# Node statistics phase: buffer rotation deepened from two sets to three, with the group loop and semaphore targets rewritten

A Trainium2 kernel in raw Bass, reviewed for correctness before it was run.

## The reference

~~~python
import numpy as np
import jax
import jax.numpy as jnp
def _softmax(x, axis=-1):
    return jax.nn.softmax(x, axis=axis)
def _gelu(x):
    return jax.nn.gelu(x, approximate=True)
def _silu(x):
    return jax.nn.silu(x)
def _sigmoid(x):
    return jax.nn.sigmoid(x)
def _layernorm(x, axis=-1, eps=1e-05):
    m = jnp.mean(x, axis=axis, keepdims=True)
    v = jnp.var(x, axis=axis, keepdims=True)
    return (x - m) / jnp.sqrt(v + eps)
def _scatter_add(tgt, idx, src, axis=0):
    return tgt.at[idx].add(src)
def _segment_sum(src, seg, n):
    return jax.ops.segment_sum(src, seg, n)
kernel_name = 'mk_gnn_preln_d2_gnn_r32_1fde11'
def setup_inputs(seed: int=0):
    np.random.seed(seed)
    _w = jnp.asarray
    def _rec_inputs():
        import jax
        import jax.numpy as jnp
        _gk = jax.random.key(seed)
        x = -8.776e-05 + 1 * jax.random.normal(jax.random.fold_in(_gk, 1), (50000, 128), jnp.float32)
        src = jax.random.randint(jax.random.fold_in(_gk, 2), (25000,), 0, 50000, jnp.int32)
        dst = jax.random.randint(jax.random.fold_in(_gk, 3), (25000,), 0, 50000, jnp.int32)
        _o = jnp.argsort(dst, stable=True)
        src = src[_o]
        dst = dst[_o]
        edge_type_4 = jax.random.randint(jax.random.fold_in(_gk, 13), (25000,), 0, 4, jnp.int32)
        node_type_3 = jax.random.randint(jax.random.fold_in(_gk, 14), (50000,), 0, 3, jnp.int32)
        return (x, src, dst, edge_type_4, node_type_3)
    x, src, dst, edge_type_4, node_type_3 = _rec_inputs()
    def _L0_gnn_setup():
        import jax, jax.numpy as jnp
        import numpy as np
        import math
        N, E, D, T, R, H = (1250, 20000, 128, 3, 4, 8)
        DK = D // H
        def _hgt_forward(node_inp, node_type, edge_index, edge_type, Wk, bk, Wq, bq, Wv, bv, Wa, ba, rel_pri, rel_att, rel_msg, skip, ln_g, ln_b):
            n = node_inp.shape[0]
            out_dim = Wk.shape[2]
            n_heads, d_k = (rel_att.shape[1], rel_att.shape[2])
            sqrt_dk = math.sqrt(d_k)
            rng = jnp.arange(n)
            def type_proj(W, b):
                all_t = jnp.einsum('ni,tio->tno', node_inp, W) + b[:, None, :]
                return all_t[node_type, rng]
            k = type_proj(Wk, bk)
            q = type_proj(Wq, bq)
            v = type_proj(Wv, bv)
            src, dst = (edge_index[0], edge_index[1])
            q_e = q[dst].reshape(-1, n_heads, d_k)
            k_e = k[src].reshape(-1, n_heads, d_k)
            v_e = v[src].reshape(-1, n_heads, d_k)
            k_rot = jnp.zeros_like(k_e)
            msg = jnp.zeros_like(v_e)
            n_rel = rel_att.shape[0]
            for r in range(n_rel):
                m = (edge_type == r)[:, None, None]
                k_rot = k_rot + jnp.where(m, jnp.einsum('ehd,hdf->ehf', k_e, rel_att[r]), 0.0)
                msg = msg + jnp.where(m, jnp.einsum('ehd,hdf->ehf', v_e, rel_msg[r]), 0.0)
            att = (q_e * k_rot).sum(-1) * rel_pri[edge_type] / sqrt_dk
            seg_max = jax.ops.segment_max(att, dst, num_segments=n)
            seg_max = jnp.where(jnp.isfinite(seg_max), seg_max, 0.0)
            ex = jnp.exp(att - seg_max[dst])
            denom = jax.ops.segment_sum(ex, dst, num_segments=n)[dst] + 1e-16
            alpha = ex / denom
            out_e = (msg * alpha[:, :, None]).reshape(-1, out_dim)
            aggr = jax.ops.segment_sum(out_e, dst, num_segments=n)
            h = jax.nn.gelu(aggr, approximate=False)
            trans_all = jnp.einsum('no,top->tnp', h, Wa) + ba[:, None, :]
            trans = trans_all[node_type, rng]
            a = jax.nn.sigmoid(skip)[node_type][:, None]
            res = trans * a + node_inp * (1.0 - a)
            mu = res.mean(-1, keepdims=True)
            var = ((res - mu) ** 2).mean(-1, keepdims=True)
            normed = (res - mu) * jax.lax.rsqrt(var + 1e-05)
            return normed * ln_g[node_type] + ln_b[node_type]
        key = jax.random.key(seed)
        ks = jax.random.split(key, 16)
        glorot = lambda k, shape, fan: jax.random.normal(k, shape, jnp.float32) * math.sqrt(2.0 / fan)
        inp = {'node_inp': jax.random.normal(ks[0], (N, D), jnp.float32), 'node_type': jax.random.randint(ks[1], (N,), 0, T), 'edge_index': jax.random.randint(ks[2], (2, E), 0, N), 'edge_type': jax.random.randint(ks[3], (E,), 0, R), 'Wk': glorot(ks[4], (T, D, D), 2 * D), 'bk': jnp.zeros((T, D), jnp.float32), 'Wq': glorot(ks[5], (T, D, D), 2 * D), 'bq': jnp.zeros((T, D), jnp.float32), 'Wv': glorot(ks[6], (T, D, D), 2 * D), 'bv': jnp.zeros((T, D), jnp.float32), 'Wa': glorot(ks[7], (T, D, D), 2 * D), 'ba': jnp.zeros((T, D), jnp.float32), 'rel_pri': jnp.ones((R, H), jnp.float32), 'rel_att': glorot(ks[8], (R, H, DK, DK), 2 * DK), 'rel_msg': glorot(ks[9], (R, H, DK, DK), 2 * DK), 'skip': jnp.ones((T,), jnp.float32), 'ln_g': jnp.ones((T, D), jnp.float32), 'ln_b': jnp.zeros((T, D), jnp.float32)}
        return inp
    _L0_gnn_all = _L0_gnn_setup()
    _L0_gnn_in = {k: v for k, v in _L0_gnn_all.items() if k in ('Wk', 'bk', 'Wq', 'bq', 'Wv', 'bv', 'Wa', 'ba', 'rel_pri', 'rel_att', 'rel_msg', 'skip', 'ln_g', 'ln_b')}
    del _L0_gnn_all
    def _L1_gnn_setup():
        import jax, jax.numpy as jnp
        import numpy as np
        N_NODES = 3125
        N_EDGES = 50000
        IN_FEATS = 128
        N_HIDDEN = 128
        def _graph_conv(h, src, dst, W, b):
            n = h.shape[0]
            ones = jnp.ones(src.shape[0], dtype=h.dtype)
            out_deg = jnp.clip(jax.ops.segment_sum(ones, src, num_segments=n), 1.0)
            in_deg = jnp.clip(jax.ops.segment_sum(ones, dst, num_segments=n), 1.0)
            h = h * jax.lax.rsqrt(out_deg)[:, None]
            agg = jax.ops.segment_sum(h[src], dst, num_segments=n)
            agg = agg * jax.lax.rsqrt(in_deg)[:, None]
            return jax.nn.relu(agg @ W + b)
        key = jax.random.key(seed)
        ks = jax.random.split(key, 8)
        features = jax.random.normal(ks[0], (N_NODES, IN_FEATS), dtype=jnp.float32)
        src = jax.random.randint(ks[1], (N_EDGES,), 0, N_NODES, dtype=jnp.int64)
        dst = jax.random.randint(ks[2], (N_EDGES,), 0, N_NODES, dtype=jnp.int64)
        W1 = jax.random.normal(ks[3], (IN_FEATS, N_HIDDEN), dtype=jnp.float32) / np.sqrt(IN_FEATS)
        b1 = jnp.zeros((N_HIDDEN,), dtype=jnp.float32)
        W2 = jax.random.normal(ks[4], (N_HIDDEN, N_HIDDEN), dtype=jnp.float32) / np.sqrt(N_HIDDEN)
        b2 = jnp.zeros((N_HIDDEN,), dtype=jnp.float32)
        return {'features': features, 'W1': W1, 'b1': b1, 'W2': W2, 'b2': b2, 'src': src, 'dst': dst}
    _L1_gnn_all = _L1_gnn_setup()
    _L1_gnn_in = {k: v for k, v in _L1_gnn_all.items() if k in ('W1', 'b1', 'W2', 'b2')}
    del _L1_gnn_all
    return {'x': x, 'src': src, 'dst': dst, 'edge_type_4': edge_type_4, 'node_type_3': node_type_3, 'L0_gnn_Wk': _L0_gnn_in['Wk'], 'L0_gnn_bk': _L0_gnn_in['bk'], 'L0_gnn_Wq': _L0_gnn_in['Wq'], 'L0_gnn_bq': _L0_gnn_in['bq'], 'L0_gnn_Wv': _L0_gnn_in['Wv'], 'L0_gnn_bv': _L0_gnn_in['bv'], 'L0_gnn_Wa': _L0_gnn_in['Wa'], 'L0_gnn_ba': _L0_gnn_in['ba'], 'L0_gnn_rel_pri': _L0_gnn_in['rel_pri'], 'L0_gnn_rel_att': _L0_gnn_in['rel_att'], 'L0_gnn_rel_msg': _L0_gnn_in['rel_msg'], 'L0_gnn_skip': _L0_gnn_in['skip'], 'L0_gnn_ln_g': _L0_gnn_in['ln_g'], 'L0_gnn_ln_b': _L0_gnn_in['ln_b'], 'L1_gnn_W1': _L1_gnn_in['W1'], 'L1_gnn_b1': _L1_gnn_in['b1'], 'L1_gnn_W2': _L1_gnn_in['W2'], 'L1_gnn_b2': _L1_gnn_in['b2']}
def reference(x, src, dst, edge_type_4, node_type_3, L0_gnn_Wk, L0_gnn_bk, L0_gnn_Wq, L0_gnn_bq, L0_gnn_Wv, L0_gnn_bv, L0_gnn_Wa, L0_gnn_ba, L0_gnn_rel_pri, L0_gnn_rel_att, L0_gnn_rel_msg, L0_gnn_skip, L0_gnn_ln_g, L0_gnn_ln_b, L1_gnn_W1, L1_gnn_b1, L1_gnn_W2, L1_gnn_b2):
    import jax
    import jax.numpy as jnp
    def _L0_gnn_ref(node_inp, node_type, edge_index, edge_type, Wk, bk, Wq, bq, Wv, bv, Wa, ba, rel_pri, rel_att, rel_msg, skip, ln_g, ln_b):
        import jax, jax.numpy as jnp
        import numpy as np
        import math
        N, E, D, T, R, H = (1250, 20000, 128, 3, 4, 8)
        DK = D // H
        def _hgt_forward(node_inp, node_type, edge_index, edge_type, Wk, bk, Wq, bq, Wv, bv, Wa, ba, rel_pri, rel_att, rel_msg, skip, ln_g, ln_b):
            n = node_inp.shape[0]
            out_dim = Wk.shape[2]
            n_heads, d_k = (rel_att.shape[1], rel_att.shape[2])
            sqrt_dk = math.sqrt(d_k)
            rng = jnp.arange(n)
            def type_proj(W, b):
                all_t = jnp.einsum('ni,tio->tno', node_inp, W) + b[:, None, :]
                return all_t[node_type, rng]
            k = type_proj(Wk, bk)
            q = type_proj(Wq, bq)
            v = type_proj(Wv, bv)
            src, dst = (edge_index[0], edge_index[1])
            q_e = q[dst].reshape(-1, n_heads, d_k)
            k_e = k[src].reshape(-1, n_heads, d_k)
            v_e = v[src].reshape(-1, n_heads, d_k)
            k_rot = jnp.zeros_like(k_e)
            msg = jnp.zeros_like(v_e)
            n_rel = rel_att.shape[0]
            for r in range(n_rel):
                m = (edge_type == r)[:, None, None]
                k_rot = k_rot + jnp.where(m, jnp.einsum('ehd,hdf->ehf', k_e, rel_att[r]), 0.0)
                msg = msg + jnp.where(m, jnp.einsum('ehd,hdf->ehf', v_e, rel_msg[r]), 0.0)
            att = (q_e * k_rot).sum(-1) * rel_pri[edge_type] / sqrt_dk
            seg_max = jax.ops.segment_max(att, dst, num_segments=n)
            seg_max = jnp.where(jnp.isfinite(seg_max), seg_max, 0.0)
            ex = jnp.exp(att - seg_max[dst])
            denom = jax.ops.segment_sum(ex, dst, num_segments=n)[dst] + 1e-16
            alpha = ex / denom
            out_e = (msg * alpha[:, :, None]).reshape(-1, out_dim)
            aggr = jax.ops.segment_sum(out_e, dst, num_segments=n)
            h = jax.nn.gelu(aggr, approximate=False)
            trans_all = jnp.einsum('no,top->tnp', h, Wa) + ba[:, None, :]
            trans = trans_all[node_type, rng]
            a = jax.nn.sigmoid(skip)[node_type][:, None]
            res = trans * a + node_inp * (1.0 - a)
            mu = res.mean(-1, keepdims=True)
            var = ((res - mu) ** 2).mean(-1, keepdims=True)
            normed = (res - mu) * jax.lax.rsqrt(var + 1e-05)
            return normed * ln_g[node_type] + ln_b[node_type]
        return _hgt_forward(node_inp, node_type, edge_index, edge_type, Wk, bk, Wq, bq, Wv, bv, Wa, ba, rel_pri, rel_att, rel_msg, skip, ln_g, ln_b)
    def _L1_gnn_ref(features, W1, b1, W2, b2, src, dst):
        import jax, jax.numpy as jnp
        import numpy as np
        N_NODES = 3125
        N_EDGES = 50000
        IN_FEATS = 128
        N_HIDDEN = 128
        def _graph_conv(h, src, dst, W, b):
            n = h.shape[0]
            ones = jnp.ones(src.shape[0], dtype=h.dtype)
            out_deg = jnp.clip(jax.ops.segment_sum(ones, src, num_segments=n), 1.0)
            in_deg = jnp.clip(jax.ops.segment_sum(ones, dst, num_segments=n), 1.0)
            h = h * jax.lax.rsqrt(out_deg)[:, None]
            agg = jax.ops.segment_sum(h[src], dst, num_segments=n)
            agg = agg * jax.lax.rsqrt(in_deg)[:, None]
            return jax.nn.relu(agg @ W + b)
        h = _graph_conv(features, src, dst, W1, b1)
        h = _graph_conv(h, src, dst, W2, b2)
        return h
    edge_index = jnp.stack([src, dst])
    h = jnp.maximum(_layernorm(x, axis=-1), 0.0)
    x = x + _L0_gnn_ref(h, node_type_3, edge_index, edge_type_4, L0_gnn_Wk, L0_gnn_bk, L0_gnn_Wq, L0_gnn_bq, L0_gnn_Wv, L0_gnn_bv, L0_gnn_Wa, L0_gnn_ba, L0_gnn_rel_pri, L0_gnn_rel_att, L0_gnn_rel_msg, L0_gnn_skip, L0_gnn_ln_g, L0_gnn_ln_b)
    h = jnp.maximum(_layernorm(x, axis=-1), 0.0)
    x = x + _L1_gnn_ref(h, L1_gnn_W1, L1_gnn_b1, L1_gnn_W2, L1_gnn_b2, src, dst)
    return x
_drawn_inputs = setup_inputs
def setup_inputs(seed=0):
    import zlib
    import numpy as np
    out = dict(_drawn_inputs(seed))
    spreads = {'L0_gnn_bk': (0.0, 0.8),
     'L0_gnn_bq': (0.0, 0.8),
     'L0_gnn_bv': (0.0, 0.1),
     'L0_gnn_ba': (0.0, 0.1),
     'L0_gnn_rel_pri': (1.0, 0.6),
     'L0_gnn_skip': (1.0, 0.2),
     'L0_gnn_ln_g': (1.0, 0.2),
     'L0_gnn_ln_b': (0.0, 0.1),
     'L1_gnn_b1': (0.0, 0.471),
     'L1_gnn_b2': (0.0, 0.1)}
    factors = {}
    for name, (base, spread) in spreads.items():
        noise = np.random.default_rng([zlib.crc32(name.encode()), seed]).standard_normal(out[name].shape)
        drawn = base * np.exp(spread * noise) if base else spread * noise
        out[name] = jnp.asarray(drawn.astype(out[name].dtype))
    for name, factor in factors.items():
        out[name] = (out[name] * factor).astype(out[name].dtype)
    return out
~~~

## The kernel before

This version passed the check below.

Parts that the change does not touch are left out, as marked.

~~~python
from contextlib import ExitStack
import concourse.bass as bass
from concourse import mybir
F32 = mybir.dt.float32
BF16 = mybir.dt.bfloat16
FP16 = mybir.dt.float16
I32 = mybir.dt.int32
ALU = mybir.AluOpType
ACT = mybir.ActivationFunctionType
AX = mybir.AxisListType
P = 128
D = 128
N = 50000
E = 25000
TYPES = 3
RELS = 4
HEADS = 8
DK = D // HEADS
ET = -(-E // P)
EP = ET * P
HALF = ET // 2
U = 4
EG = ET // U
NT = -(-N // P)
NP = NT * P
LO = NT
NG = 17
NGROUPS = NT // NG
GN = NG * P
LASTN = N - (NGROUPS - 1) * GN
LASTFULL = LASTN // NG
LASTREST = LASTN - LASTFULL * NG
TG = 7
TGROUPS = ET // TG
RW = 136
C_RSTD, C_NMR, C_TYPE, C_SO, C_SI, C_IDX = 128, 129, 130, 133, 134, 135
SKIP = 100000
RESET = -1.0e38
EPS = 1e-5
SPLIT = 3
K9 = TYPES * SPLIT
CW = 129
GW = 256
# ... lines 44 to 46 left out
def hgt_then_graphconv(nc, x, src, dst, edge_type, node_type, Wk, bk, Wq, bq, Wv, bv, Wa, ba, rel_pri, rel_att,
                       rel_msg, skip, ln_g, ln_b, W1, b1, W2, b2, out):
    top = ExitStack()
    with top, nc.allow_non_contiguous_dma(reason="small parameter and index lists"):
        def dram(name, shape, dt):
            return nc.dram_tensor(name, shape, dt, kind="Internal").ap()
# ... lines 53 to 65 left out
        def sb_in(ctx):
            return lambda name, shape, dt: ctx.enter_context(nc.sbuf_tensor(name, shape, dt))
        def ps_in(ctx):
            return lambda name, shape, dt: ctx.enter_context(nc.psum_tensor(name, shape, dt))
        def sem_in(ctx):
            return lambda name: ctx.enter_context(nc.semaphore(name))
        def phase_sems(prefix=""):
            held = []
            def take(name):
                held.append(nc.alloc_semaphore(prefix + name))
# ... lines 76 to 104 left out
        count = sb("count", [1, 1], I32)
        def edge_groups(eng, body):
            body(0, True, False)
            with eng.Fori(1, EG - 1) as i:
                body(i, False, False)
            body(EG - 1, False, True)
        def aggregate(st, tmp, mean, var, link):
            nc.vector.tensor_tensor(tmp[:, 0], st[:, :, 1], st[:, :, 4], ALU.add)
            nc.vector.tensor_tensor(tmp[:, 1], st[:, :, 1], st[:, :, 4], ALU.subtract)
# ... lines 114 to 118 left out
        turn = {}
        def settle(eng, name):
            if name not in turn:
                turn[name] = sem(f"turn_{name}")
            eng.sem_inc(turn[name], 1)
        def sort_edges():
            with ExitStack() as ctx:
# ... lines 126 to 140 left out
                K = 7
                with nc.Block() as block:
                    @block.sync
                    def _(sp):
                        sp.dma_start(all_i[:], dst_pad[1:1 + P].partition_broadcast(P)).then_inc(row_in, 16)
                        with sp.Fori(1, ET) as t:
                            sp.wait_ge(row_set, t)
                            settle(sp, "sp")
# ... lines 149 to 158 left out
                    def _(pool):
                        pool.memset(earlier[:], 1.0).then_inc(tri, 1)
                        pool.wait_ge(tri, 1)
                        pool.affine_select(out=earlier[:], in_=earlier[:], compare_op=ALU.is_ge, fill=0.0, base=-1,
                                           pattern=[[-1, P]], channel_multiplier=1).then_inc(tri, 1)
                        with pool.Fori(0, ET) as t:
                            pool.wait_ge(ready, t + 1)
                            settle(pool, "pool")
# ... lines 167 to 172 left out
                    def _(dve):
                        with dve.Fori(0, ET) as t:
                            dve.wait_ge(row_in, t * 16 + 16)
                            dve.tensor_scalar(all_f[:, bass.ds(t * P, P)], all_i[:], 0.5, None, ALU.add).then_inc(row_set, 1)
# ... lines 177 to 179 left out
                        dve.wait_ge(row_set, ET + 1)
                        def tile(t, first):
                            n = [0]
                            def link(ins):
# ... lines 184 to 190 left out
                            link(dve.reduce_sum(rank[:, 1:2], same[:], AX.X))
                            if not first:
                                dve.wait_ge(sent, t * 48)
                            link(dve.scalar_tensor_tensor(place[:], rank[:, 0:1], 1.0, rank[:, 1:2], ALU.add, ALU.add))
# ... lines 195 to 197 left out
                            assert n[0] == K
                        tile(0, True)
                        with dve.Fori(1, ET) as t:
                            tile(t, False)
                clear()
        with ExitStack() as ctx:
            lb, lp = sb_in(ctx), ps_in(ctx)
            ls, clear = phase_sems("list_")
            pad_i = lb("pad_i", [1, 2, P], I32)
            pair_i = lb("pair_i", [P, 2, ET], I32)
            pair_f = lb("pair_f", [P, 2, ET], F32)
            falls = lb("falls", [P, ET], F32)
# ... lines 210 to 216 left out
            summed = ls("summed")
            with nc.Block() as block:
                @block.sync
                def _(sp):
# ... lines 221 to 252 left out
                def _(pe):
                    pe.wait_ge(falls_step, 4)
                    nc.tensor.matmul(total[:], falls_p[:], ones[:], start=True, stop=True).then_inc(summed, 1)
            clear()
        falling = nc.values_load(count[0:1, 0:1], min_val=0, max_val=EP)
        with nc.If(falling > 0):
            sort_edges()
        with ExitStack() as ctx:
            lb, lp = sb_in(ctx), ps_in(ctx)
            ls, clear = phase_sems()
            rows = lb("rows", [HALF, 5, 2, P], I32)
            rowf = lb("rowf", [HALF, 5, 2, P], F32)
            flag = lb("flag", [HALF, 3, 2, P], F32)
            rel_flag = lb("rel_flag", [HALF, RELS, 2, P], BF16)
            cols = lb("cols", [P, 4, ET], F32)
            hilo = lb("hilo", [P, 2, 2, ET], F32)
            hi_i = lb("hi_i", [P, 2, ET], I32)
            iota_i = lb("iota_i", [P, LO], I32)
            iota_h = lb("iota_h", [P, LO], FP16)
            kk_i = lb("kk_i", [P, K9], I32)
            row_i = lb("row_i", [K9, 1], I32)
            rowk = lb("rowk", [K9, 4], F32)
            rowk_i = lb("rowk_i", [K9, 1], I32)
            hot_hi = lb("hot_hi", [P, U, 2, P], BF16)
            hot_lo = lb("hot_lo", [P, U, 2, LO], BF16)
            deg = lb("deg", [P, 2, LO], F32)
            node_f = lb("node_f", [P, LO], F32)
            node_i = lb("node_i", [P, LO], I32)
            cum = lb("cum", [P, LO], F32)
            has = lb("has", [P, LO], F32)
# ... lines 283 to 314 left out
            stored = ls("stored")
            with nc.Block() as block:
                @block.sync
                def _(sp):
# ... lines 319 to 381 left out
                def _(dve):
# ... lines 383 to 417 left out
                    for s, k in ((0, 2), (1, 0)):
                        link(dve.tensor_scalar(hi_i[:, s], cols[:, k], -(LO - 1) / 2.0, 1.0 / LO, ALU.add, ALU.mult))
                        link(dve.tensor_copy(hilo[:, s, 0], hi_i[:, s]))
                        link(dve.scalar_tensor_tensor(hilo[:, s, 1], hilo[:, s, 0], -float(LO), cols[:, k], ALU.mult, ALU.add))
                    def hot(g, first, last):
                        for u in range(U):
                            t = g * U + u
                            if not first:
                                dve.wait_ge(hists, t - U + 1)
                            for s in range(2):
# ... lines 428 to 457 left out
                                link(dve.scalar_tensor_tensor(o[:], p[:, k], rowk[0:rows_n, 2:3], o[:], ALU.mult, ALU.add))
                    dve.wait_ge(hists, ET)
                    for s in range(2):
                        link(dve.tensor_scalar_max(deg[:, s], hist[s][:], 1.0))
                    dve.tensor_scalar_min(has[:], hist[1][:], 1.0).then_inc(vec, 1)
                    n[0] += 1
                    link(dve.tensor_tensor_scan(cum[:], hist[1][:], zero[:], 0.0, ALU.add, ALU.add))
                    dve.sem_inc(tot_ready, 1)
                    dve.wait_ge(offs_ready, 1)
                    link(dve.tensor_scalar(cum[:], cum[:], offs[:], -1.0, ALU.add, ALU.add))
                    link(dve.tensor_tensor(cum[:], cum[:], node_f[:], ALU.subtract))
                    link(dve.tensor_tensor(cum[:], cum[:], has[:], ALU.mult))
                    link(dve.tensor_tensor(at3[:, 2], cum[:], node_f[:], ALU.add))
                    dve.wait_ge(powed, 1)
                    link(dve.reciprocal(power[:], power[:]))
                    link(dve.tensor_tensor(at3[:, 0:2], power[:], power[:], ALU.mult))
                    link(dve.tensor_tensor(at3[:, 0:2], at3[:, 0:2], deg[:], ALU.mult))
                    link(dve.tensor_scalar(at3[:, 0:2], at3[:, 0:2], -0.5, 1.5, ALU.mult, ALU.add))
                    link(dve.tensor_tensor(at3[:, 0:2], at3[:, 0:2], power[:], ALU.mult))
                    dve.sem_inc(deg_ready, 1)
                @block.tensor
                def _(pe):
                    pe.wait_ge(pool_c, 6)
                    pe.wait_ge(flags_ready, 1)
                    for c in range(2):
                        for k, at in enumerate((0, 1, 3, 4)):
                            nc.tensor.transpose(tp[c][:, k], rowf[:, at, c], ident[0:HALF, 0:HALF]).then_inc(tps, 1)
                    def product(g, first, last):
                        for u in range(U):
                            t = g * U + u
                            pe.wait_ge(hots, 4 * t + 4)
                            for s in range(2):
                                m = nc.tensor.matmul(hist[s][:], hot_hi[:, u, s], hot_lo[:, u, s],
                                                     start=first and u == 0, stop=last and u == U - 1)
                            m.then_inc(hists, 1)
                    edge_groups(pe, product)
                    pe.wait_ge(tot_ready, 1)
                    nc.tensor.matmul(offs[:], upper[:], cum[:, LO - 1:LO], start=True, stop=True).then_inc(offs_ready, 1)
            with nc.Block() as block:
                @block.sync
                def _(sp):
                    sp.dma_start(t1[EP:EP + 1], t1d[:]).then_inc(stored, 16)
                    sp.wait_ge(stored, 16 * 8)
            clear()
        def node_groups(eng, body):
            body(0, 0, True, False)
            body(1, 1, True, False)
            with eng.Fori(1, (NGROUPS - 1) // 2) as i:
                body(2 * i, 0, False, False)
                body(2 * i + 1, 1, False, False)
            body(NGROUPS - 1, 0, False, True)
        with ExitStack() as ctx:
            lb = sb_in(ctx)
            ls, clear = phase_sems()
            xr = [lb(f"xr{b}", [P, NG, RW], F32) for b in range(2)]
            ar = [lb(f"ar{b}", [P, 3, NG], F32) for b in range(2)]
            ty = [lb(f"ty{b}", [P, NG], I32) for b in range(2)]
            st = [lb(f"st{b}", [P, NG, 6], F32) for b in range(2)]
            mv = [lb(f"mv{b}", [P, NG], F32) for b in range(2)]
            ve = [lb(f"ve{b}", [P, NG], F32) for b in range(2)]
            mh = lb("mh", [P, NG], F32)
            tmp = lb("tmp", [P, 3, NG], F32)
            half_set = ls("half_set")
            loaded = [ls(f"loaded{b}") for b in range(2)]
            written = [ls(f"written{b}") for b in range(2)]
            stats = ls("stats")
            var_ready = ls("var_ready")
            rstd_ready = ls("rstd_ready")
            row_ready = ls("row_ready")
            pad_set = ls("pad_set")
            with nc.Block() as block:
                @block.sync
                def _(sp):
                    def load(g, b, first, last):
                        if not first:
                            sp.wait_ge(written[b], wr(g, b))
                        if not last:
                            sp.dma_start(xr[b][:, :, 0:D], x[bass.ds(g * GN, GN)].rearrange("(p j) d -> p j d", p=P)).then_inc(loaded[b], 16)
                            sp.dma_start(ty[b][:], node_type[bass.ds(g * GN, GN)].rearrange("(p j) -> p j", p=P)).then_inc(loaded[b], 16)
                        else:
                            sp.wait_ge(pad_set, 1)
                            n0 = g * GN
                            n1 = n0 + LASTFULL * NG
                            sp.dma_start(xr[b][0:LASTFULL, :, 0:D], x[n0:n1].rearrange("(p j) d -> p j d", j=NG)).then_inc(loaded[b], 16)
                            sp.dma_start(xr[b][LASTFULL:LASTFULL + 1, 0:LASTREST, 0:D], x[n1:N].rearrange("(p j) d -> p j d", p=1)).then_inc(loaded[b], 16)
                            sp.dma_start(ty[b][0:LASTFULL], node_type[n0:n1].rearrange("(p j) -> p j", j=NG)).then_inc(loaded[b], 16)
                            sp.dma_start(ty[b][LASTFULL:LASTFULL + 1, 0:LASTREST], node_type[n1:N].rearrange("(p j) -> p j", p=1)).then_inc(loaded[b], 16)
                        sp.dma_start(ar[b][:], attr[:, bass.ds(g * GN, GN)].rearrange("k (p j) -> p k j", p=P)).then_inc(loaded[b], 16)
                    def wr(g, b):
                        return (g - b) * 8
                    node_groups(sp, load)
                @block.scalar
                def _(act):
                    def write(g, b, first, last):
                        act.wait_ge(row_ready, g + 1)
                        act.dma_start(xt[bass.ds(g * GN, GN)].rearrange("(p j) w -> p j w", p=P), xr[b][:]).then_inc(written[b], 16)
                    node_groups(act, write)
                    act.wait_ge(written[0], 16 * (NGROUPS // 2 + 1))
                    act.wait_ge(written[1], 16 * (NGROUPS // 2))
                @block.gpsimd
                def _(pool):
                    pool.memset(mh[:], -0.5).then_inc(half_set, 1)
                    pool.wait_ge(half_set, 1)
                    def rstd(g, b, first, last):
                        pool.wait_ge(var_ready, g + 1)
                        settle(pool, "pool")
                        pool.tensor_tensor(xr[b][:, :, C_RSTD], ve[b][:], mh[:], ALU.pow).then_inc(rstd_ready, 1)
                    node_groups(pool, rstd)
                @block.vector
                def _(dve):
                    def norm(g, b, first, last):
                        if last:
                            dve.wait_ge(written[b], 16 * (g // 2))
                            dve.memset(xr[b][:], 0.0).then_inc(stats, 1)
                            dve.memset(ty[b][:], 0).then_inc(stats, 1)
                            dve.wait_ge(stats, 6 * g + 2)
                            dve.sem_inc(pad_set, 1)
                        s0 = g * 6 + (2 if last else 0)
                        dve.wait_ge(loaded[b], (g - b) * 24 + (16 * 5 if last else 48))
                        for j in range(NG):
                            i = dve.bn_stats(st[b][:, j], xr[b][:, j, 0:D])
                        i.then_inc(stats, 1)
                        dve.wait_ge(stats, s0 + 1)
                        k = [s0 + 1]
                        def link(ins):
                            k[0] += 1
                            ins.then_inc(stats, 1)
                            dve.wait_ge(stats, k[0])
                        aggregate(st[b], tmp, mv[b][:], ve[b][:], link).then_inc(var_ready, 1)
                        dve.tensor_tensor(xr[b][:, :, C_TYPE:C_TYPE + TYPES],
                                          ty[b][:].rearrange("p (j o) -> p j o", o=1).to_broadcast([P, NG, TYPES]),
                                          iota3[:, 0:TYPES].rearrange("p (o t) -> p o t", o=1).to_broadcast([P, NG, TYPES]),
                                          ALU.is_equal).then_inc(stats, 1)
                        dve.tensor_copy(xr[b][:, :, C_SO:C_IDX + 1].rearrange("p j k -> p k j"), ar[b][:]).then_inc(stats, 1)
                        dve.wait_ge(rstd_ready, g + 1)
                        dve.scalar_tensor_tensor(xr[b][:, :, C_NMR], mv[b][:], -1.0, xr[b][:, :, C_RSTD], ALU.mult,
                                                 ALU.mult).then_inc(stats, 1)
                        dve.wait_ge(stats, s0 + 6)
                        dve.sem_inc(row_ready, 1)
                    node_groups(dve, norm)
            clear()
        def rows_phase(edges):
            G, groups = (TG, TGROUPS) if edges else (NG, NGROUPS)
            name = "edge" if edges else "node"
            CB = 1 if edges else 3
            banks = 4
            g_banks = 3 if edges else 4
            cols = 4 * D if edges else CW
            parts = -(-G // CB)
            pairs = -(-G // 2)
            ctx = ExitStack()
            with ctx:
                def lb(n, shape, dt):
                    return ctx.enter_context(nc.sbuf_tensor(f"{name}_{n}", shape, dt))
                def lp(n, shape, dt):
                    return ctx.enter_context(nc.psum_tensor(f"{name}_{n}", shape, dt))
                ls, clear = phase_sems(name + "_")
                three = range(3)
                xr = [lb(f"xr{b}", [P, G, RW], F32) for b in three]
                hb = [lb(f"hb{b}", [P, G, D], F32) for b in three]
                rs = [lb(f"rs{b}", [P, G, D], F32) for b in three]
                hs = [lb(f"hs{b}", [P, G, D], F32) for b in three]
                ot = [lb(f"ot{b}", [P, G, D], F32) for b in three]
                oh = [lb(f"oh{b}", [K9, G * P], BF16) for b in three]
                st = lb("st", [P, G, 6], F32)
                tmp = lb("tmp", [P, 3, G], F32)
                mean = [[lb(f"mean{k}{b}", [P, G], F32) for b in three] for k in range(2)]
                var = [[lb(f"var{k}{b}", [P, G], F32) for b in three] for k in range(2)]
                rstd = [[lb(f"rstd{k}{b}", [P, G], F32) for b in three] for k in range(2)]
                nmr = [[lb(f"nmr{k}{b}", [P, G], F32) for b in three] for k in range(2)]
                so = [lb(f"so{b}", [P, G], F32) for b in three]
# ... lines 629 to 636 left out
                else:
                    t9 = [lb(f"t9{b}", [K9, G * P], I32) for b in three]
                pc = lp("pc", [P, banks, 512], F32)
                pg = lp("pg", [P, g_banks, 2, GW], F32)
                loaded = [ls(f"loaded{b}") for b in three]
                half_set, gl_done, h_done, oc_ready, ohp_ready, oh_ready = (
                    ls("half_set"), ls("gl_done"), ls("h_done"), ls("oc_ready"), ls("ohp_ready"), ls("oh_ready"))
# ... lines 644 to 651 left out
                per_load = 16 if edges else 32
                def steps(eng, body):
                    for i in range(2):
                        for b in three:
                            body(i, b)
                    with eng.Fori(2, (groups - 1) // 3) as i:
                        for b in three:
                            body(i, b)
                    for g in range((groups - 1) // 3 * 3, groups + 2):
                        body(g // 3, g % 3)
                def real(g):
                    return not isinstance(g, int) or 0 <= g < groups
                def later(g, k):
                    return not isinstance(g, int) or g >= k
                with nc.Block() as block:
                    @block.sync
                    def _(sp):
                        def load(g, b):
                            if later(g, 3):
                                sp.wait_ge(so_taken, g - 2)
# ... lines 672 to 676 left out
                            if edges:
                                sp.dma_start(xr[b][:], xd_rows[bass.ds(g * (G * P), G * P)].rearrange("(t p) w -> p t w", p=P)).then_inc(loaded[b], 16)
                            else:
                                sp.dma_start(xr[b][:], xt[bass.ds(g * GN, GN)].rearrange("(p j) w -> p j w", p=P)).then_inc(loaded[b], 16)
                                if later(g, 3):
                                    sp.wait_ge(oh_ready, g - 2)
                                    settle(sp, "sp")
                                sp.dma_start(t9[b][:], type_pad[bass.ds(g * GN, GN)].partition_broadcast(K9)).then_inc(loaded[b], 16)
                        def step(i, b):
                            g = i * 3 + b
                            p = (b - 1) % 3
                            ip = i - (b == 0)
                            if isinstance(g, int) and g == 0:
                                load(0, 0)
                            if real(g + 1):
                                load(g + 1, (b + 1) % 3)
                            if real(g - 1):
                                sp.wait_ge(ot_done, g)
                                settle(sp, "sp")
                                if edges:
                                    sp.dma_start(x1_rows[bass.ds((g - 1) * (G * P), G * P)].rearrange("(t p) w -> p t w", p=P), ot[p][:]).then_inc(ot_out[p], 16)
                                elif isinstance(g, int) and g == groups:
                                    n0 = (g - 1) * GN
                                    n1 = n0 + LASTFULL * NG
                                    sp.dma_start(out[n0:n1].rearrange("(p j) d -> p j d", j=NG), ot[p][0:LASTFULL]).then_inc(ot_out[p], 16)
                                    sp.dma_start(out[n1:N].rearrange("(p j) d -> p j d", p=1), ot[p][LASTFULL:LASTFULL + 1, 0:LASTREST]).then_inc(ot_out[p], 16)
                                else:
                                    sp.dma_start(out[bass.ds((g - 1) * GN, GN)].rearrange("(p j) d -> p j d", p=P), ot[p][:]).then_inc(ot_out[p], 16)
                        steps(sp, step)
                        for b in three:
                            n = (groups - b + 2) // 3
                            sp.wait_ge(hs_out[b], 16 * n)
                            sp.wait_ge(ot_out[b], 16 * (n + (not edges and (groups - 1) % 3 == b)))
                    @block.gpsimd
                    def _(pool):
                        pool.memset(mh[:], -0.5).then_inc(half_set, 1)
                        pool.wait_ge(half_set, 1)
                        def step(i, b):
# ... lines 715 to 717 left out
                            if real(g):
                                pool.wait_ge(var2_ready, g + 1)
                                settle(pool, "pool")
                                pool.tensor_tensor(rstd[0][b][:], var[0][b][:], mh[:], ALU.pow).then_inc(rstd2_ready, 1)
                            if real(g - 1):
                                pool.wait_ge(var3_ready, g)
                                settle(pool, "pool")
                                pool.tensor_tensor(rstd[1][p][:], var[1][p][:], mh[:], ALU.pow).then_inc(rstd3_ready, 1)
                                if later(g, 4):
                                    pool.wait_ge(ot_out[p], ip * 16)
# ... lines 728 to 734 left out
                    def _(act):
                        def clipped(i, g, b):
                            act.wait_ge(loaded[b], i * per_load + per_load)
                            if later(g, 3):
                                act.wait_ge(c_read, (g - 2) * parts)
                            for j in range(G):
                                nc.scalar.activation(hb[b][:, j], xr[b][:, j, 0:D], ACT.Relu, bias=xr[b][:, j, C_NMR:C_NMR + 1],
                                                     scale=xr[b][:, j, C_RSTD:C_RSTD + 1]).then_inc(h_done, 1)
                            if edges:
                                settle(act, "act")
                                nc.scalar.activation(gl[b][:], agg[:, bass.ds(g * (G * P), G * P)], ACT.Gelu).then_inc(gl_done, 1)
                        def step(i, b):
                            g = i * 3 + b
                            p = (b - 1) % 3
                            ip = i - (b == 0)
                            if isinstance(g, int) and g == 0:
                                clipped(0, 0, 0)
                            if edges and real(g):
# ... lines 753 to 774 left out
                            if real(g):
                                act.wait_ge(nm2_ready, g + 1)
                                for j in range(G):
                                    nc.scalar.activation(rs[b][:, j], rs[b][:, j], ACT.Identity, bias=nmr[0][b][:, j:j + 1],
                                                         scale=rstd[0][b][:, j:j + 1]).then_inc(y_done, 1)
                        steps(act, step)
                    @block.tensor
                    def _(pe):
                        def step(i, b):
# ... lines 784 to 786 left out
                            if real(g):
# ... lines 788 to 796 left out
                                for k in range(parts):
# ... lines 798 to 802 left out
                                    for j in range(k * CB, min(G, k * CB + CB)):
                                        at = (j % CB) * cols
                                        lhs = oh[b][:, j * P:(j + 1) * P] if edges else oh[b][:, bass.DynSlice(j, P, step=G)]
                                        if edges:
                                            nc.tensor.matmul(pc[:, bank, D:4 * D], gl[b][:, j * P:(j + 1) * P], w_a[:], start=True, stop=True)
                                        m = nc.tensor.matmul(pc[:, bank, at:at + (D if edges else CW)], lhs, tab9[:, 0:D if edges else CW], start=True, stop=True)
                                    m.then_inc(c_ready, 1)
                            if real(g - 1):
                                for k in range(pairs):
# ... lines 812 to 815 left out
                                    for j in range(2 * k, min(G, 2 * k + 2)):
                                        lhs = oh[p][:, j * P:(j + 1) * P] if edges else oh[p][:, bass.DynSlice(j, P, step=G)]
                                        nc.tensor.matmul(pg[:, k % g_banks, j % 2, 0:D], lhs, tab9[:, CW:CW + D], start=True, stop=True)
                                        nc.tensor.matmul(pg[:, k % g_banks, j % 2, D:GW], lhs, tab9[:, CW + D:CW + GW], start=True, stop=False)
                                        m = nc.tensor.matmul(pg[:, k % g_banks, j % 2, D:GW], ident[:], xr[p][:, j, 0:D], start=False, stop=True)
                                    m.then_inc(g_ready, 1)
                        steps(pe, step)
                    @block.vector
                    def _(dve):
                        K1 = 3 + (G * TYPES + 3 if edges else 0)
                        K2 = 3 + pairs
                        def chain(sem_, base, count, total):
                            def link(ins):
# ... lines 829 to 831 left out
                                dve.wait_ge(sem_, base + count[0])
                            return link
                        def first_half(i, g, b):
                            k = [0]
                            link = chain(c1, g * K1, k, K1)
                            dve.wait_ge(loaded[b], i * per_load + per_load)
                            if edges:
                                if later(g, 1):
                                    dve.wait_ge(ohp_ready, g)
                                hot = xr[b][:, :, C_TYPE:C_TYPE + TYPES]
                                dve.tensor_copy(oc[:], hot.rearrange("p j (t o) -> p j t o", o=1).to_broadcast([P, G, TYPES, SPLIT])).then_inc(oc_ready, 1)
                                link(dve.tensor_tensor(am[:], hot, a3[:].rearrange("p (o t) -> p o t", o=1).to_broadcast([P, G, TYPES]), ALU.mult))
# ... lines 844 to 880 left out
                            for j in range(G):
                                m = dve.bn_stats(st[:, j], rs[b][:, j])
                            link(m)
                            aggregate(st, tmp, mean[0][b][:], var[0][b][:], link).then_inc(var2_ready, 1)
                        def slope(g, b):
                            dve.wait_ge(rstd2_ready, g + 1)
                            dve.scalar_tensor_tensor(nmr[0][b][:], mean[0][b][:], -1.0, rstd[0][b][:], ALU.mult, ALU.mult).then_inc(nm2_ready, 1)
                        def second_half(i, g, b, between):
                            k = [0]
                            link = chain(c2, g * K2, k, K2)
                            if later(g, 3):
                                dve.wait_ge(nm3_ready, g - 2)
                            dve.tensor_copy(so[b][:], xr[b][:, :, C_SO]).then_inc(so_taken, 1)
                            for q in range(pairs):
                                js = slice(2 * q, min(G, 2 * q + 2))
# ... lines 896 to 902 left out
                            for j in range(G):
                                m = dve.bn_stats(st[:, j], rs[b][:, j])
                            link(m)
                            aggregate(st, tmp, mean[1][b][:], var[1][b][:], link).then_inc(var3_ready, 1)
                            assert k[0] == K2
                        def last_slope(g, b):
                            dve.wait_ge(rstd3_ready, g + 1)
                            dve.wait_ge(so_taken, g + 1)
                            if later(g, 3):
                                dve.wait_ge(hs_done, g - 2)
                            dve.tensor_tensor(sc3[b][:], rstd[1][b][:], so[b][:], ALU.mult).then_inc(sc3_ready, 1)
                            dve.wait_ge(sc3_ready, g + 1)
                            dve.scalar_tensor_tensor(nmr[1][b][:], mean[1][b][:], -1.0, sc3[b][:], ALU.mult, ALU.mult).then_inc(nm3_ready, 1)
# ... lines 916 to 928 left out
                clear()
        rows_phase(False)
        agg_ctx = ExitStack()
        agg = sb_in(agg_ctx)("agg", [P, EP], F32)
        def edge_steps(eng, body, lag, ring=U):
            head = -(-(lag + ring) // ring)
            for i in range(head):
# ... lines 936 to 948 left out
        with ExitStack() as ctx:
            lb, lp = sb_in(ctx), ps_in(ctx)
            ls, clear = phase_sems()
            W = 2 * P
# ... lines 953 to 993 left out
            PAIRS = ET // 2
            with nc.Block() as block:
# ... lines 996 to 1096 left out
                def _(pe):
                    def step(i, u):
                        g, v, n, real, again = lagged(i, u, 2)
                        if real:
# ... lines 1101 to 1103 left out
                            for t in range(TYPES):
                                nc.tensor.matmul(tpb[:, 0, 3], w_q[:, t], hT[:, v, 1, t], start=t == 0, stop=False)
                            nc.tensor.matmul(tpb[:, 0, 3], bias18[:, 2], typesT[:, v], start=False, stop=True).then_inc(q_seen, 1)
                        g, v, n, real, again = lagged(i, u, 1)
                        if real:
# ... lines 1109 to 1147 left out
                        if real:
                            h, cs = v // 2, slice(v % 2 * P, v % 2 * P + P)
                            pe.wait_ge(prod_ready, n + 1)
                            if v % 2 == 0 and again:
                                pe.wait_ge(diff_ready, (g * 2 + h - 1) * 2)
                            nc.tensor.matmul(att[h][:, cs], head_sum[:], prod[:, v % 2], start=True, stop=True).then_inc(att_ready, 1)
                    pe.wait_ge(heads_set, 2)
                    pe.wait_ge(bias_in, 16 * 2 * TYPES)
                    edge_steps(pe, step, 5)
                @block.vector
                def _(dve):
# ... lines 1159 to 1165 left out
                    C_PAIR = 3
# ... lines 1167 to 1227 left out
        R = 14
        HR = R // 2
        def conv_phase(second):
            name = "conv2" if second else "conv1"
            ctx = ExitStack()
            with ctx:
                def lb(n, shape, dt):
                    return ctx.enter_context(nc.sbuf_tensor(f"{name}_{n}", shape, dt))
                def lp(n, shape, dt):
                    return ctx.enter_context(nc.psum_tensor(f"{name}_{n}", shape, dt))
# ... lines 1238 to 1256 left out
                with nc.Block() as block:
                    @block.gpsimd
                    def _(pool):
                        pool.wait_ge(idx_ready, 1)
                        settle(pool, "pool")
                        def step(i, u):
# ... lines 1263 to 1274 left out
                            if second and real:
# ... lines 1276 to 1285 left out
                                pool.indirect_dma_start(out=out, out_offset=bass.IndirectOffsetOnAxis(ap=oring[:, v], axis=0),
                                                        in_=res[:, v, :], in_offset=None, bounds_check=N - 1,
                                                        oob_is_err=False).then_inc(stored[v], 16)
                        edge_steps(pool, step, 8 if second else 0, R)
                        if second:
# ... lines 1291 to 1329 left out
                    def _(pe):
                        def step(i, u):
# ... lines 1332 to 1341 left out
                            if real:
                                pe.wait_ge(s_ready, n + 1)
                                if not isinstance(n, int) or n >= 2:
                                    pe.wait_ge(v_ready, n - 1)
                                nc.tensor.matmul(pm[:, v % 2, 0:D], sT[:, v], w[:], start=True, stop=True).then_inc(m_ready, 1)
                        edge_steps(pe, step, 1, R)
                    @block.vector
# ... lines 1349 to 1377 left out
_INS = ['x', 'src', 'dst', 'edge_type_4', 'node_type_3', 'L0_gnn_Wk', 'L0_gnn_bk', 'L0_gnn_Wq', 'L0_gnn_bq', 'L0_gnn_Wv',
        'L0_gnn_bv', 'L0_gnn_Wa', 'L0_gnn_ba', 'L0_gnn_rel_pri', 'L0_gnn_rel_att', 'L0_gnn_rel_msg', 'L0_gnn_skip',
        'L0_gnn_ln_g', 'L0_gnn_ln_b', 'L1_gnn_W1', 'L1_gnn_b1', 'L1_gnn_W2', 'L1_gnn_b2']
_OUTS = [((N, D), 'float32')]
def kernel(**inputs):
# ... lines 1383 to 1388 left out
    for name in _INS:
        a = _np.ascontiguousarray(inputs[name])
        arrays[f"in_{name}_dram"] = a
        args.append(nc.dram_tensor(f"in_{name}_dram", a.shape, _mybir.dt.from_np(a.dtype), kind="ExternalInput").ap())
    for i, (shape, dtype) in enumerate(_OUTS):
        dt = _mybir.dt.from_np(_np.dtype(dtype))
        args.append(nc.dram_tensor(f"out_{i}_dram", shape, dt, kind="ExternalOutput").ap())
# ... lines 1396 to 1400 left out
~~~

## The change

The phase that loads node rows, computes layer-norm statistics and writes the widened rows to `xt` used two buffer sets. The new version rotates three sets, so that a load can run while one group is computed and another is being stored. `node_groups` now peels three groups, loops over triples, and runs the remaining groups statically. It hands each body the turn number of its buffer, and the `loaded` and `written` targets are derived from that number.

~~~diff
--- before.py
+++ after.py
@@ -499,39 +499,41 @@
                     sp.dma_start(t1[EP:EP + 1], t1d[:]).then_inc(stored, 16)
                     sp.wait_ge(stored, 16 * 8)
             clear()
         def node_groups(eng, body):
-            body(0, 0, True, False)
-            body(1, 1, True, False)
-            with eng.Fori(1, (NGROUPS - 1) // 2) as i:
-                body(2 * i, 0, False, False)
-                body(2 * i + 1, 1, False, False)
-            body(NGROUPS - 1, 0, False, True)
+            whole = (NGROUPS - 1) // 3
+            for b in range(3):
+                body(b, b, 0, False)
+            with eng.Fori(1, whole) as i:
+                for b in range(3):
+                    body(3 * i + b, b, i, False)
+            for g in range(3 * whole, NGROUPS):
+                body(g, g % 3, whole, g == NGROUPS - 1)
         with ExitStack() as ctx:
             lb = sb_in(ctx)
             ls, clear = phase_sems()
-            xr = [lb(f"xr{b}", [P, NG, RW], F32) for b in range(2)]
-            ar = [lb(f"ar{b}", [P, 3, NG], F32) for b in range(2)]
-            ty = [lb(f"ty{b}", [P, NG], I32) for b in range(2)]
-            st = [lb(f"st{b}", [P, NG, 6], F32) for b in range(2)]
-            mv = [lb(f"mv{b}", [P, NG], F32) for b in range(2)]
-            ve = [lb(f"ve{b}", [P, NG], F32) for b in range(2)]
+            xr = [lb(f"xr{b}", [P, NG, RW], F32) for b in range(3)]
+            ar = [lb(f"ar{b}", [P, 3, NG], F32) for b in range(3)]
+            ty = [lb(f"ty{b}", [P, NG], I32) for b in range(3)]
+            st = [lb(f"st{b}", [P, NG, 6], F32) for b in range(3)]
+            mv = [lb(f"mv{b}", [P, NG], F32) for b in range(3)]
+            ve = [lb(f"ve{b}", [P, NG], F32) for b in range(3)]
             mh = lb("mh", [P, NG], F32)
             tmp = lb("tmp", [P, 3, NG], F32)
             half_set = ls("half_set")
-            loaded = [ls(f"loaded{b}") for b in range(2)]
-            written = [ls(f"written{b}") for b in range(2)]
+            loaded = [ls(f"loaded{b}") for b in range(3)]
+            written = [ls(f"written{b}") for b in range(3)]
             stats = ls("stats")
             var_ready = ls("var_ready")
             rstd_ready = ls("rstd_ready")
             row_ready = ls("row_ready")
             pad_set = ls("pad_set")
             with nc.Block() as block:
                 @block.sync
                 def _(sp):
-                    def load(g, b, first, last):
-                        if not first:
-                            sp.wait_ge(written[b], wr(g, b))
+                    def load(g, b, turn, last):
+                        if not isinstance(g, int) or g >= 3:
+                            sp.wait_ge(written[b], turn * 16)
                         if not last:
                             sp.dma_start(xr[b][:, :, 0:D], x[bass.ds(g * GN, GN)].rearrange("(p j) d -> p j d", p=P)).then_inc(loaded[b], 16)
                             sp.dma_start(ty[b][:], node_type[bass.ds(g * GN, GN)].rearrange("(p j) -> p j", p=P)).then_inc(loaded[b], 16)
                         else:
@@ -542,39 +544,37 @@
                             sp.dma_start(xr[b][LASTFULL:LASTFULL + 1, 0:LASTREST, 0:D], x[n1:N].rearrange("(p j) d -> p j d", p=1)).then_inc(loaded[b], 16)
                             sp.dma_start(ty[b][0:LASTFULL], node_type[n0:n1].rearrange("(p j) -> p j", j=NG)).then_inc(loaded[b], 16)
                             sp.dma_start(ty[b][LASTFULL:LASTFULL + 1, 0:LASTREST], node_type[n1:N].rearrange("(p j) -> p j", p=1)).then_inc(loaded[b], 16)
                         sp.dma_start(ar[b][:], attr[:, bass.ds(g * GN, GN)].rearrange("k (p j) -> p k j", p=P)).then_inc(loaded[b], 16)
-                    def wr(g, b):
-                        return (g - b) * 8
                     node_groups(sp, load)
                 @block.scalar
                 def _(act):
-                    def write(g, b, first, last):
+                    def write(g, b, turn, last):
                         act.wait_ge(row_ready, g + 1)
                         act.dma_start(xt[bass.ds(g * GN, GN)].rearrange("(p j) w -> p j w", p=P), xr[b][:]).then_inc(written[b], 16)
                     node_groups(act, write)
-                    act.wait_ge(written[0], 16 * (NGROUPS // 2 + 1))
-                    act.wait_ge(written[1], 16 * (NGROUPS // 2))
+                    for b in range(3):
+                        act.wait_ge(written[b], 16 * ((NGROUPS - b + 2) // 3))
                 @block.gpsimd
                 def _(pool):
                     pool.memset(mh[:], -0.5).then_inc(half_set, 1)
                     pool.wait_ge(half_set, 1)
-                    def rstd(g, b, first, last):
+                    def rstd(g, b, turn, last):
                         pool.wait_ge(var_ready, g + 1)
                         settle(pool, "pool")
                         pool.tensor_tensor(xr[b][:, :, C_RSTD], ve[b][:], mh[:], ALU.pow).then_inc(rstd_ready, 1)
                     node_groups(pool, rstd)
                 @block.vector
                 def _(dve):
-                    def norm(g, b, first, last):
+                    def norm(g, b, turn, last):
                         if last:
-                            dve.wait_ge(written[b], 16 * (g // 2))
+                            dve.wait_ge(written[b], 16 * turn)
                             dve.memset(xr[b][:], 0.0).then_inc(stats, 1)
                             dve.memset(ty[b][:], 0).then_inc(stats, 1)
                             dve.wait_ge(stats, 6 * g + 2)
                             dve.sem_inc(pad_set, 1)
                         s0 = g * 6 + (2 if last else 0)
-                        dve.wait_ge(loaded[b], (g - b) * 24 + (16 * 5 if last else 48))
+                        dve.wait_ge(loaded[b], turn * 48 + (16 * 5 if last else 48))
                         for j in range(NG):
                             i = dve.bn_stats(st[b][:, j], xr[b][:, j, 0:D])
                         i.then_inc(stats, 1)
                         dve.wait_ge(stats, s0 + 1)
~~~

## The check

The check is the build for the chip, then a run in the instruction-level simulator with its race detector on. The run must end, and the outputs must be finite and agree with the reference within bounds. The ways it can end:

A. it passes
B. a data race: two accesses to the same memory (SBUF, PSUM or DRAM) that nothing orders, a PSUM bank conflict among them
C. a semaphore race: a wait that different increments can meet, or an increment or clear that is not ordered with a wait and can change what the wait sees
D. deadlock or hang: instructions wait on each other for ever, whether the build finds the cycle, the simulator stops, or the run times out
E. NaN or inf turns up in an output or on the way
F. wrong values: finite, but they differ from the reference by more than the check allows
G. a read of memory that was never written or still holds another tile's data, or an access out of bounds
H. the build refuses the kernel: no space, an operand or instruction that the hardware rules do not allow, or a check of the builder such as low-precision accumulation
I. the chip stops the program with an error

## The review, before the run

**Group coverage.** NT = 391 and NG = 17, so NGROUPS = 23 and `whole = (NGROUPS - 1) // 3` = 7.
- The prologue runs groups 0 to 2 with turn 0.
- `Fori(1, whole)` runs i = 1 to 6, which is groups 3 to 20. The end is exclusive, as the old loop (i = 1 to 10, then group 22) required.
- The tail runs g = 21 (b 0, turn 7, not last) and g = 22 (b 1, turn 7, last).
- Each group runs once, in the same order on all engines, and turn equals g // 3 throughout.

**`written[b]`, act to sp.** Before load g, `sp.wait_ge(written[b], turn * 16)` needs turn completed stores from that buffer.
- The earlier groups on that buffer number exactly g // 3. Group 21 needs 112 from groups 0, 3, …, 18, which is seven stores.
- No further store on that buffer can be issued before this load, so the count is exact and no other DMA can fill it.
- Groups 0 to 2 skip the wait.
- The final act waits are 16·8, 16·8 and 16·7. They match 8, 8 and 7 groups, so `xt` is complete before `clear()` and the next phase.

**`loaded[b]`, sp to dve.** A normal group adds three DMAs, 48 in all.
- The wait is `turn * 48 + 48`. Group 21 waits for 384, eight loads on buffer 0. Buffer 2 ends at 336 for seven.
- The last group has four split loads plus `ar`, 80 in all. Its wait is 7·48 + 80 = 416 on buffer 1, which is the full total.
- Every load is waited for before the semaphores are cleared.

**Last group.** The dve waits for `written[b]` at 16·7 on buffer 1 (groups 1, 4, …, 19) before `memset(xr[b])`.
- sp holds its loads on `pad_set`, which follows `stats` ≥ 6·22 + 2.
- There is no cycle. The dve reaches this point after group 21, whose load sp issued before blocking on `pad_set`.

**Buffer reuse.** The next load into `xr[b]`, `ar[b]` and `ty[b]` follows the store of the same buffer. That store follows `row_ready`, which follows the dve's `stats` wait at s0 + 6.
- The dve and Pool column writes for g + 3 are ordered behind the old store through written, sp, `loaded`, dve and then `var_ready`.
- `ve[b]` is read by Pool, and the dve waits for `rstd_ready` before leaving the group.
- `tmp` stays single, but it is used only by the dve, which still finishes one group before the next.

**`stats`, `var_ready`, `rstd_ready`, `row_ready`.** All are indexed by g, which is still consecutive. There are six `stats` increments per group, with two extra only in the last, so these are unchanged.

**Name shadowing.** The bodies take a parameter called `turn`, and an outer dict `turn` serves `settle`. `settle` closes over the outer dict, and the parameter is local to each body. Nothing rebinds the name in the enclosing function, so `settle(pool, "pool")` inside `rstd` still works.

**Dynamic indices.** In the loop g is `3 * i + b`, at most 20, so `x` is read up to row 45,696. Group 21 ends at 47,872, below 50,000. `isinstance(g, int)` is false for the loop expression, so the wait is emitted. `rows_phase` already uses the same forms with three bodies per trip.

**Uninitialised reads.** Columns 0–127 come from the load, or from memset plus load in the last group. Columns 128–135 are written by Pool and the dve. The full-row store reads nothing unwritten.

**Space.** `xr` takes 17·136·4 = 9,248 bytes per partition, so three sets with their small tiles need about 30 KB. `rows_phase` later holds well over 130 KB. Two more semaphores are taken, and `rows_phase` takes more than this phase does.

**Numerics.** The arithmetic is untouched.

**Least trust.** The tail targets in `norm` and `load` for g = 22 deserve it, because buffer and turn changed together there. They check out with 112 and 416. What remains is a caller of `node_groups` or a name clash in the omitted lines, and nothing shown suggests either.

Chances: A 94%, B 1.5%, C 1%, D 1%, E 0.2%, F 0.6%, G 0.4%, H 1.2%, I 0.1%.

Forecast: A.

## The result

The version passed the check.

## Which parts matter

Each of these was run through the same check:

- the change without its part at lines 531 to 547 (from `def load(g, b, first, last):`) of the kernel before: was refused by the build ("ValueError: Cannot take boolean of RuntimeValue at compile time! Try & or | instead /   line 531, in hgt_then_graphconv: @block.sync /   line 550, in _: node_groups(sp, load)")
- the change without its part at lines 555 to 561 (from `act.wait_ge(written[0], 16 * (NGROUPS // 2 + 1))`) of the kernel before: deadlocked ("DeadlockException: Deadlock detected! / simulate(): machine quiescent with 5 timeline(s) still parked — deadlock: /   core 0 I-1039: parked on SemWait { wait: SyncWait { sync_type: semaphore, id: 104, ant_name: Some("written0"), wait_mode: sem_ge_imm, wait_value: Some(192), wait_reg: None }, receive_overhead_ns: 4 }")
- the change without its part at lines 568 to 576 (from `def norm(g, b, first, last):`) of the kernel before: deadlocked ("DeadlockException: Deadlock detected! / simulate(): machine quiescent with 17 timeline(s) still parked — deadlock: /   core 0 I-1064: parked on SemWait { wait: SyncWait { sync_type: semaphore, id: 110, ant_name: Some("var_ready"), wait_mode: sem_ge_reg, wait_value: None, wait_reg: Some("Pool_tmp_1061") }, receive_overhead_ns: 8 }")

## Why

**What the pass rests on.** The rotation moved from two buffer sets to three, and every count that depends on the period moved with it. NGROUPS is 23 and `whole` is 7, so `node_groups` peels groups 0 to 2, loops i = 1 to 6 over groups 3 to 20, and finishes with 21 and 22. On every path `turn` equals g // 3, the number of earlier groups on that buffer.

**Reload after store.** The load of group g overwrites `xr[b]`, which the store of group g − 3 reads. What orders them is `sp.wait_ge(written[b], turn * 16)`: each earlier store adds 16, and exactly `turn` stores precede. For group 21 that is 112, from groups 0, 3, …, 18.

The run without this part kept the old `load`, whose third parameter is `first`. In the loop that argument is now the loop value, so `if not first:` asks for its truth while building. The build refused it with "Cannot take boolean of RuntimeValue at compile time!". The old target was wrong as well: `(g - b) * 8` gives 24 per turn at a period of three, where a store adds only 16. That refusal came first, so the effect of the count is not run.

**Loads landed before statistics.** The wait is now `turn * 48` plus 48, or plus 80 in the last group. The run without this part kept `(g - b) * 24`.
- Group 3 on buffer 0 then asks for 72 + 48 = 120, while groups 0 and 3 supply only 96.
- In sp's order, the next load into buffer 0 is group 6, and it stands behind its wait on `written[0]`.
- In act's order, the store of group 3 stands behind `row_ready`.
- In the dve's order, the `row_ready` increment for group 3 comes after the stuck wait.

So the dve waits for sp, sp for act, and act for the dve. Pool waits for `var_ready`, which the dve would raise later in the same group. The tool printed that last wait, held in a register as a wait inside the loop would be. The printed part does not show the `loaded` wait, so the 120 is read from the code.

**The last group.** Group 22 sits on buffer 1, turn 7. The dve waits for 112 on `written[1]`, clears the tiles and raises `pad_set`. Its loads come after sp's wait on `pad_set`, and they take `loaded[1]` to 7·48 + 80 = 416, the value waited for. The old `16 * (g // 2)` would ask for 176 where seven stores give 112. The deadlock at group 3 comes earlier, so this is not shown on its own.

**End of phase.** `16 * ((NGROUPS - b + 2) // 3)` gives 128, 128 and 112, matching 8, 8 and 7 groups. The run without this part parked on `written0` with `wait_value: Some(192)`, from 16·12. In act's order that wait follows all its stores, which bring buffer 0 to 128. Nothing is left to raise it.

**Opposite slips.** A target that is too low would not by itself block its wait. `(turn - 1) * 16` in `load` would let sp overwrite a row set that act may still be storing. This is not run.

**Unchanged counts.** `stats`, `var_ready`, `rstd_ready` and `row_ready` are indexed by g, which still runs through 0 to 22 in order.

**Not settled.** The runs left out whole parts, so no single target inside a part was tested alone. How `phase_sems` releases its semaphores is in omitted lines. No timing is shown, so whether a third set helps is open.

## On a chip

Nothing shown ran on a chip. The DMA page of the Trainium skill says that only the full increment means the data has landed and asks for a semaphore per in-flight slot; the code waits for full counts on one `loaded` and one `written` semaphore per buffer, so that ordering should carry over. Any gain in speed is unmeasured.

## The review in hindsight

The forecast was right. The deciding step was to express every target as a sum over one buffer's groups: "The earlier groups on that buffer number exactly g // 3", then 112, 384, 416 and the final 128, 128, 112. Two of the three runs with a part left out deadlocked where the old targets disagree with those sums: 192 against 128 at the end of act, and by count 120 against 96 at group 3.

The point "`isinstance(g, int)` is false for the loop expression, so the wait is emitted" also mattered. The old `if not first:` is what the build refused once the loop value was passed in its place. The review saw that the new guard works, but did not remark that the new argument makes the guard's change compulsory.

The name clash between the parameter `turn` and the dict used by `settle` was raised and closed by scope, which the pass bears out. The review named the tail targets for group 22 as least trusted. The `loaded` target, which the review also checked, matters as much throughout, since by count the old form already blocks at group 3.

## What to carry to other kernels

When the number of buffer sets changes, recompute every semaphore target that encodes the old period: reload waits, load-complete waits, the special last group and the drain at the end. Here a part left with a stale drain target and a part left with stale load-complete targets each hung the kernel. When a flag argument becomes a loop value, look for Python `if` or `not` on it, because the build refuses to take its truth. Keep one semaphore per in-flight buffer, as the DMA page of the Trainium skill advises, and check that no later transfer on that semaphore can be issued before the wait is met, since such a transfer could fill the count.
